# A change to a kernel

A Trainium2 kernel in raw Bass. Each change is traced through the code before it is run; then its result is given, and at the end why.

## The inputs

The reference program's inputs, by name, type and shape:

~~~text
L0_attn_X: float32 [2, 1024, 128]
L0_attn_Wq: float32 [8, 8]
L0_attn_Wk: float32 [8, 8]
L0_attn_Wv: float32 [8, 8]
L0_attn_Wo: float32 [128, 128]
L0_attn_bo: float32 [128]
L0_ffn_w_gate: float32 [128, 8]
L0_ffn_b_gate: float32 [8]
L0_ffn_W1: float32 [8, 128, 512]
L0_ffn_b1: float32 [8, 512]
L0_ffn_W2: float32 [8, 512, 128]
L0_ffn_b2: float32 [8, 128]
L1_attn_W_attn: float32 [128, 384]
L1_attn_b_attn: float32 [384]
L1_attn_W_proj: float32 [128, 128]
L1_attn_b_proj: float32 [128]
L1_attn_bias_table: float32 [32, 16]
L1_ffn_W_gate: float32 [128, 8]
L1_ffn_b_gate: float32 [8]
L1_ffn_W1: float32 [8, 128, 128]
L1_ffn_b1: float32 [8, 128]
L1_ffn_W2: float32 [8, 128, 128]
L1_ffn_b2: float32 [8, 128]
L2_attn_Wq: float32 [128, 128]
L2_attn_bq: float32 [128]
L2_attn_Wk: float32 [128, 128]
L2_attn_bk: float32 [128]
L2_attn_Wv: float32 [128, 128]
L2_attn_bv: float32 [128]
L2_attn_Wo: float32 [128, 128]
L2_attn_bo: float32 [128]
L2_ffn_w_gate: float32 [352, 128]
L2_ffn_w_up: float32 [352, 128]
L2_ffn_w_down: float32 [128, 352]
L3_attn_ln_w: float32 [128]
L3_attn_ln_b: float32 [128]
L3_attn_Wh: float32 [128, 512]
L3_attn_bh: float32 [512]
L3_attn_Wqk: float32 [128, 128]
L3_attn_bqk: float32 [128]
L3_attn_qk_w: float32 [4, 128]
L3_attn_qk_b: float32 [4, 128]
L3_attn_rel_table: float32 [32]
L3_attn_Wout: float32 [256, 128]
L3_attn_bout: float32 [128]
L3_ffn_attn_mask: bool [512, 512]
L3_ffn_Wg: float32 [128, 16]
L3_ffn_Wq: float32 [16, 128, 64]
L3_ffn_bq: float32 [16, 64]
L3_ffn_Wkv: float32 [16, 128, 128]
L3_ffn_bkv: float32 [16, 128]
L3_ffn_Wo: float32 [16, 64, 128]
L3_ffn_bo: float32 [128]
L3_ffn_ln_g: float32 [128]
L3_ffn_ln_b: float32 [128]
~~~

## The kernel

This version passes the check below. Parts that the changes do not touch are left out, as marked.

~~~python
from contextlib import ExitStack
import numpy as np
import concourse.bass as bass
from concourse import mybir
F32 = mybir.dt.float32
BF16 = mybir.dt.bfloat16
I32 = mybir.dt.int32
ALU = mybir.AluOpType
ACT = mybir.ActivationFunctionType
AX = mybir.AxisListType
P = 128
BATCH = 2
SEQ = 1024
TOK = BATCH * SEQ
NT = TOK // P
BT = SEQ // P
HEADS = 16
# ... lines 18 to 26 left out
LN_EPS = 1e-5
NEG = -1e30
# ... lines 29 to 34 stand in the diff
    def done(self, ins):
        self.n += 1
        ins.then_inc(self.sem, 1)
    def settle(self):
        if self.base is None:
            self.eng.wait_ge(self.sem, self.n)
        else:
            self.eng.wait_ge(self.sem, self.base + self.n)
    def step(self, ins):
        self.done(ins)
        self.settle()
    def enter(self, index, per_turn):
        self.start, self.turn, self.base = self.n, per_turn, index * per_turn
    def leave(self, turns):
        assert self.n - self.start == self.turn, (self.n - self.start, self.turn)
        self.n, self.base = self.start + self.turn * turns, None
def rows_bcast(ap, parts):
# ... lines 52 to 58 stand in the diff
        stats = sb("stats", [P, NT, 6])
        mv = sb("mv", [P, NT, 2])
        std = sb("std", [P, NT])
        rstd = sb("rstd", [P, NT])
        eps = sb("eps", [P, 1])
        tp = ctx.enter_context(nc.psum_tensor(f"{name}_tp", [P, 4, 4, P], F32))
        var_ready, std_ready, xn_ready, turned, copied = (
            sem(n) for n in ("var_ready", "std_ready", "xn_ready", "turned", "copied"))
        block = ctx.enter_context(nc.Block())
        @block.vector
        def _(dve):
# ... lines 70 to 74 left out
            for t in range(NT):
                last = nc.vector.bn_aggr(mv[:, t, :], stats[:, t, :])
            last.then_inc(var_ready, 1)
# ... lines 78 to 84 stand in the diff
            act.wait_ge(var_ready, 1)
            nc.scalar.activation(std[:], mv[:, :, 1], ACT.Sqrt, bias=eps[:]).then_inc(std_ready, 1)
            for g in range(NT // 4):
                act.wait_ge(turned, g + 1)
                nc.scalar.copy(S.xnT[:, g * 512:(g + 1) * 512],
                               tp[:, g].rearrange("p a b -> p (a b)")).then_inc(copied, 1)
            act.wait_ge(copied, NT // 4)
        @block.tensor
        def _(pe):
# ... lines 94 to 100 stand in the diff
        sb = lambda n, s, d=F32: ctx.enter_context(nc.sbuf_tensor(f"{name}_{n}", s, d))
        sem = lambda n: nc.alloc_semaphore(f"{name}_{n}")
# ... lines 103 to 106 left out
        ps = ctx.enter_context(nc.psum_tensor(f"{name}_ps", [P, 2, 2, 512], F32))
# ... lines 108 to 113 left out
        block = ctx.enter_context(nc.Block())
# ... lines 115 to 172 left out
        def _(pool):
            nc.gpsimd.memset(S.vo[:, 1:, :], 0.0).then_inc(v_filled, 1)
            pool.wait_ge(v_filled, 1)
            nc.gpsimd.memset(v[:, :, :, :, HD:HD + 1], 1.0).then_inc(v_filled, 1)
        @block.sync
        def _(sp):
            for i, (b, side) in enumerate(jobs):
                sp.wait_ge(split, i + 1)
                for n, pair in enumerate(PAIRS):
                    sp.dma_start(S.stack[b, :, n, side, :], parts[:, i % 2, pair[side], :]
# ... lines 183 to 189 stand in the diff
    LATE, TURN = uses.index("late"), uses.index("turn")
    LEAD = 9 if causal else 8
# ... lines 192 to 197 left out
    G = len(groups)
    STEPS = QUAD * G
# ... lines 200 to 202 left out
    with nc.cleanup_on_exit(), ExitStack() as ctx:
        sb = lambda n, s, d=F32: ctx.enter_context(nc.sbuf_tensor(f"{name}_{n}", s, d))
        sem = lambda n: nc.alloc_semaphore(f"{name}_{n}")
# ... lines 206 to 211 left out
        if weights is not None:
            blocks = weights.shape[1] // FP4 // 2
# ... lines 214 to 219 left out
        a_loaded = [sem(f"a_loaded{pr}") for pr in range(2)]
        b_loaded = [sem(f"b_loaded{buf}") for buf in range(2)]
        rows_loaded = [sem(f"rows_loaded{pr}") for pr in range(2)]
# ... lines 223 to 228 stand in the diff
        @block.sync
# ... lines 230 to 282 left out
        @block.gpsimd
# ... lines 284 to 289 stand in the diff
        def _(pe):
            def transpose_maxima(index, bank, pr):
                pe.wait_ge(m_empty, index)
                nc.tensor.transpose(mbank[0:2 * BT, bank, 0:P], negmax[:, pr, :], S.ident[:]).then_inc(m_full, 1)
# ... lines 294 to 440 left out
def project_phase(nc, S, name, w, bias, linear=None):
    BQ = HEADS // QUAD
    with nc.cleanup_on_exit(), ExitStack() as ctx:
        sb = lambda n, s, d=F32: ctx.enter_context(nc.sbuf_tensor(f"{name}_{n}", s, d))
        sem = lambda n: nc.alloc_semaphore(f"{name}_{n}")
# ... lines 446 to 451 left out
        tp = ctx.enter_context(nc.psum_tensor(f"{name}_tp", [P, 2, 512], F32))
        pr = ctx.enter_context(nc.psum_tensor(f"{name}_pr", [P, 2, 512], F32))
        o_turned, r_ready, y_ready, y_turned, copied, product, added, biased, den_ready = (
            sem(n) for n in ("o_turned", "r_ready", "y_ready", "y_turned", "copied", "product", "added", "biased",
                             "den_ready"))
        block = ctx.enter_context(nc.Block())
# ... lines 458 to 485 left out
        def _(dve):
# ... lines 487 to 489 left out
            for i in range(NT + 2):
# ... lines 491 to 509 left out
                if t >= 0:
                    dve.wait_ge(product, t + 1)
                    nc.vector.tensor_tensor(S.x[:, t, :], pr[:, t % 2, 0:P], xb[:, t, :],
                                            ALU.add).then_inc(added, 1)
        @block.scalar
        def _(act):
            for t in range(NT):
                act.wait_ge(y_turned, t + 1)
                if t >= 2:
# ... lines 519 to 524 stand in the diff
    HB = 4
    E = EXPERTS
    with nc.cleanup_on_exit(), ExitStack() as ctx:
        sb = lambda n, s, d=F32: ctx.enter_context(nc.sbuf_tensor(f"{name}_{n}", s, d))
        sem = lambda n: nc.alloc_semaphore(f"{name}_{n}")
        logit, expo, tie, pick, left, pick2, w = (
            sb(n, [P, NT, E]) for n in ("logit", "expo", "tie", "pick", "left", "pick2", "w"))
        mx = sb("mx", [P, 8, NT])
# ... lines 533 to 535 left out
        hid = sb("hid", [P, 2, MC, CH])
        prod = sb("prod", [P, 2, CH])
        total = S.vo[:, 0:TOK // SEQ, :].rearrange("p q s -> p (q s)")
        gp = ctx.enter_context(nc.psum_tensor(f"{name}_gp", [P, 512], F32))
        hp = ctx.enter_context(nc.psum_tensor(f"{name}_hp", [P, HB, 512], F32))
        yp = ctx.enter_context(nc.psum_tensor(f"{name}_yp", [P, 2, 512], F32))
        wb_loaded = [sem(f"wb_loaded{i}") for i in range(4)]
        gated, shifted, exped, w_ready, w_turned, wT_ready, w_stored, wE_loaded, h_full, h_done, y_full, y_empty, summed, summed_start, turned, added = (
            sem(n) for n in ("gated", "shifted", "exped", "w_ready", "w_turned", "wT_ready", "w_stored",
                             "wE_loaded", "h_full", "h_done", "y_full", "y_empty", "summed",
                             "summed_start", "turned", "added"))
        block = ctx.enter_context(nc.Block())
        @block.tensor
        def _(pe):
# ... lines 550 to 554 left out
            def hidden(c, e):
                for m in range(MC):
                    k = e * MC + m
                    pe.wait_ge(h_done, c * (E * MC) + (k + 1))
                    nc.tensor.matmul(hp[:, k % HB, :], w1[:, e, m * P:(m + 1) * P],
                                     S.xnT[:, bass.ds(c * CH, CH)], start=True, stop=True).then_inc(h_full, 1)
            def output(c, e):
                pe.wait_ge(h_done, c * (E * MC) + (e + 1) * MC + HB)
                pe.wait_ge(y_empty, c * E + (e + 1))
                for m in range(MC):
                    last = nc.tensor.matmul(yp[:, e % 2, :], w2[:, e, m, :], hid[:, e % 2, m, :],
                                            start=m == 0, stop=m == MC - 1)
                last.then_inc(y_full, 1)
# ... lines 568 to 581 left out
            pe.wait_ge(h_done, TOK // CH * E * MC + HB)
            pe.wait_ge(summed, E * (TOK // CH))
            for t in range(NT):
                if t >= HB:
                    pe.wait_ge(added, t - HB + 1)
                nc.tensor.matmul(hp[:, t % HB, 0:P], wE[:, t * P:(t + 1) * P], b2, start=True, stop=False)
                nc.tensor.matmul(hp[:, t % HB, 0:P], total[:, t * P:(t + 1) * P], S.ident[:],
# ... lines 589 to 597 stand in the diff
                    act.wait_ge(y_full, c * E + (e + 1))
                    for m in range(MC):
                        k = e * MC + m
                        act.wait_ge(h_full, c * (E * MC) + (k + 1))
                        nc.scalar.activation(hid[:, e % 2, m, :], hp[:, k % HB, :], ACT.Relu,
                                             bias=b1[:, k:k + 1]).then_inc(h_done, 1)
# ... lines 604 to 614 left out
            def turn(c, more):
                for e in range(E):
                    if e < 4 or more:
                        sp.wait_ge(y_empty, c * E + (e + 3))
                        load_wb(c + (e + 4) // E, (e + 4) % E)
# ... lines 620 to 623 left out
        def _(dve):
            own = Order(nc, ctx, dve, f"{name}_dve")
            logit3 = logit[:]
            def row_max(i, src):
                own.step(nc.vector.tensor_reduce(mx[:, i, :], src[:], AX.X, ALU.max))
                return mx[:, i, :].unsqueeze(2).to_broadcast([P, NT, E])
            def best(i, src, out):
                m = row_max(i, src)
                own.step(nc.vector.tensor_tensor(tie[:], src[:], m, ALU.is_ge))
                own.step(nc.vector.tensor_tensor(tie[:], tie[:], S.falling[:].unsqueeze(1).to_broadcast([P, NT, E]),
                                                 ALU.mult))
                m = row_max(i + 1, tie)
                own.step(nc.vector.tensor_tensor(out[:], tie[:], m, ALU.is_equal))
            dve.sem_inc(y_empty, 2)
# ... lines 638 to 659 stand in the diff
            dve.wait_ge(summed_start, 1)
            with dve.Fori(0, TOK // CH) as c:
                for e in range(E):
                    dve.wait_ge(y_full, c * E + (e + 3))
                    dve.wait_ge(wb_loaded[e % 4], c * 32 + (16 + 16 * (e // 4)))
                    nc.vector.tensor_tensor(prod[:, e % 2, :], yp[:, e % 2, :], wb[:, e % 4, :],
                                            ALU.mult).then_inc(y_empty, 1)
# ... lines 667 to 669 left out
                    part = total[:, bass.ds(c * CH, CH)]
# ... lines 671 to 674 left out
def linear_phase(nc, S, name, qT, state):
    with nc.cleanup_on_exit(), ExitStack() as ctx:
        sb = lambda n, s, d=F32: ctx.enter_context(nc.sbuf_tensor(f"{name}_{n}", s, d))
        sem = lambda n: nc.alloc_semaphore(f"{name}_{n}")
        z = sb("z", [P, 2, 512])
        low = sb("low", [P, 2, 512])
        expo = sb("expo", [P, 2, 512])
        k = sb("k", [P, NT, P])
        v = sb("v", [P, NT, P + 1])
        ps = ctx.enter_context(nc.psum_tensor(f"{name}_ps", [P, 2, 512], F32))
# ... lines 685 to 689 left out
        G = NT // 4
        block = ctx.enter_context(nc.Block())
# ... lines 692 to 722 left out
        def _(act):
            for i in range(2 * G):
                act.wait_ge(low_ready, i + 1)
                if i >= 2:
                    act.wait_ge(act_ready, i - 1)
                nc.scalar.activation(expo[:, i % 2, :], low[:, i % 2, :], ACT.Exp).then_inc(exp_ready, 1)
# ... lines 729 to 774 left out
def fp4_steps(nc, own, src, out, blocks, tmp):
# ... lines 776 to 778 left out
    spread = lambda a: a.unsqueeze(2).to_broadcast([P, blocks, FP4])
    u, magic = tmp["u"][:, 0:n], tmp["magic"][:, 0:n]
    inv, big = tmp["inv"][:, 0:blocks], tmp["big"][:, 0:blocks]
    own.step(V.tensor_reduce(big, wide(src), AX.X, ALU.max, apply_absolute_value=True))
# ... lines 783 to 789 left out
    rounded = V.tensor_tensor(u, u, magic, ALU.subtract)
# ... lines 791 to 794 left out
def fp4_phase(nc, S, name):
# ... lines 796 to 798 left out
    G = 2
    NG = NT // G
    with nc.cleanup_on_exit(), ExitStack() as ctx:
        sb = lambda n, s, d=F32: ctx.enter_context(nc.sbuf_tensor(f"{name}_{n}", s, d))
        sem = lambda n: nc.alloc_semaphore(f"{name}_{n}")
# ... lines 804 to 815 left out
        ps = ctx.enter_context(nc.psum_tensor(f"{name}_ps", [P, 2, 2, 512], F32))
        tp = ctx.enter_context(nc.psum_tensor(f"{name}_tp", [P, 2, 512], F32))
        po = ctx.enter_context(nc.psum_tensor(f"{name}_po", [P, 2, 512], F32))
        x_ready, turned, copied, gu, siluted, h_ready, rounded, hq_ready, h_turned, h_copied, down, added = (
            sem(n) for n in ("x_ready", "turned", "copied", "gate_up", "silu", "h_ready",
                             "rounded", "hq_ready", "h_turned", "h_copied", "down", "added"))
        block = ctx.enter_context(nc.Block())
# ... lines 823 to 897 left out
        def _(pool):
            for g in range(NG):
                pool.wait_ge(rounded, g + 1)
                if g >= 2:
                    pool.wait_ge(h_turned, G * (g - 1))
                nc.gpsimd.tensor_tensor(fp4_wide(hq[:, g % 2, :]), fp4_wide(turns[g % 2]["u"][:]),
                                        turns[g % 2]["big"][:].unsqueeze(2).to_broadcast([P, G * F // FP4, FP4]),
                                        ALU.mult).then_inc(hq_ready, 1)
# ... lines 906 to 931 left out
HIDDEN = 2 * P
def renorm_phase(nc, S, name):
    with nc.cleanup_on_exit(), ExitStack() as ctx:
        sb = lambda n, s, d=F32: ctx.enter_context(nc.sbuf_tensor(f"{name}_{n}", s, d))
        sem = lambda n: nc.alloc_semaphore(f"{name}_{n}")
        stats = sb("stats", [P, NT, 6])
        mv = sb("mv", [P, NT, 2])
        std = sb("std", [P, NT])
        rstd = sb("rstd", [P, NT])
# ... lines 941 to 944 left out
        tp = ctx.enter_context(nc.psum_tensor(f"{name}_tp", [P, 4, 4, P], F32))
        var_ready, std_ready, z_ready, zw_ready, side, turned, copied = (
            sem(n) for n in ("var_ready", "std_ready", "z_ready", "zw_ready", "side", "turned", "copied"))
        block = ctx.enter_context(nc.Block())
# ... lines 949 to 975 left out
        def _(pool):
            for g in range(NT // 4):
                s = slice(4 * g, 4 * g + 4)
                pool.wait_ge(z_ready, 4 * g + 4)
                for i, op in ((2, ALU.mult), (3, ALU.add), (4, ALU.add)):
                    src = z[:, s] if i == 2 else zg[:, s]
                    nc.gpsimd.tensor_tensor(zg[:, s], src, row(i), op).then_inc(side, 1)
                    pool.wait_ge(side, 3 * g + i - 1)
        @block.scalar
        def _(act):
            act.wait_ge(var_ready, 1)
            nc.scalar.activation(std[:], mv[:, :, 1], ACT.Sqrt, bias=eps[:]).then_inc(std_ready, 1)
            for g in range(NT // 4):
                act.wait_ge(turned, g + 1)
                nc.scalar.copy(S.xnT[:, g * 512:(g + 1) * 512],
                               tp[:, g].rearrange("p a b -> p (a b)")).then_inc(copied, 1)
            act.wait_ge(copied, NT // 4)
        @block.tensor
        def _(pe):
            for g in range(NT // 4):
                pe.wait_ge(zw_ready, g + 1)
                for t in range(4):
                    last = nc.tensor.transpose(tp[:, g, t, :], zw[:, 4 * g + t, :], S.ident[:])
                last.then_inc(turned, 1)
def gau_phase(nc, S, name):
    with nc.cleanup_on_exit(), ExitStack() as ctx:
        sb = lambda n, s, d=F32: ctx.enter_context(nc.sbuf_tensor(f"{name}_{n}", s, d))
        sem = lambda n: nc.alloc_semaphore(f"{name}_{n}")
# ... lines 1004 to 1013 left out
        gated = sb("gated", [P, 2, HIDDEN])
# ... lines 1015 to 1018 left out
        ps = ctx.enter_context(nc.psum_tensor(f"{name}_ps", [P, 2, 512], F32))
# ... lines 1020 to 1030 left out
        G = NT // 4
        affine = ((quad_q, 0), (lin_q, 1), (quad_k, 2), (lin_k, 3))
        block = ctx.enter_context(nc.Block())
        @block.sync
        def _(sp):
            sp.wait_ge(row_ready, 1)
            sp.dma_start(S.row3_dram, row[:]).then_inc(row_stored, 16)
            sp.wait_ge(row_stored, 16)
            sp.dma_start(b_rev[:], bass.AP(S.row3_dram.tensor, 0, [[1, P], [1, P]])).then_inc(rev_loaded, 16)
# ... lines 1040 to 1092 left out
            def turn(t):
                pe.wait_ge(gated_ready, t + 1)
                if t >= 2:
                    pe.wait_ge(gT_ready, t - 1)
                    pe.wait_ge(added, t - 1)
                for j in range(2):
                    last = nc.tensor.transpose(pg[:, t % 2, j * P:(j + 1) * P], gated[:, t % 2, j * P:(j + 1) * P],
                                               S.ident[:])
                last.then_inc(g_full, 1)
# ... lines 1102 to 1163 left out
            def weights(t):
                s = t % 2
                dve.wait_ge(a_full, t + 1)
                own.done(nc.vector.tensor_tensor(sim[:, s, :], pa[:, s, 0:P], biasT[:], ALU.add))
                own.step(nc.vector.tensor_tensor(lin[:, s, :], pa[:, s, P:2 * P], S.lin_mask[:], ALU.mult))
                own.step(nc.vector.scalar_tensor_tensor(sq[:, s, :], sim[:, s, :], 0.0, sim[:, s, :], ALU.max,
                                                        ALU.mult))
                if t >= 2:
                    dve.wait_ge(o_full, t - 1)
                nc.vector.tensor_tensor(amat[:, s, :], sq[:, s, :], lin[:, s, :], ALU.add).then_inc(a_ready, 1)
# ... lines 1174 to 1208 left out
def group_masks():
    i = np.arange(P)
    same = (i[:, None] // GROUP == i[None, :] // GROUP) & (i[:, None] <= i[None, :])
# ... lines 1212 to 1217 stand in the diff
    with nc.cleanup_on_exit(), ExitStack() as ctx:
        sb = lambda n, s, d=F32: ctx.enter_context(nc.sbuf_tensor(f"setup_{n}", s, d))
        sem = lambda n: nc.alloc_semaphore(f"setup_{n}")
        tall = sb("tall", [P, 3, HD])
# ... lines 1222 to 1228 stand in the diff
        brow = sb("brow", [HEADS, P + NEAR])
        brow2 = sb("brow2", [HEADS, P + NEAR])
        bparts = sb("bparts", [HEADS, PARTS, P + NEAR], BF16)
        ps = ctx.enter_context(nc.psum_tensor("setup_ps", [P, 8, 512], F32))
        consts, first, blocks, blocked, rest, zeroed, ones_set, ones_loaded, turned, copied, stored, rel_ready = (
            sem(n) for n in ("consts", "first", "blocks", "blocked", "rest", "zeroed", "ones_set",
                             "ones_loaded", "turned", "copied", "stored", "rel"))
        block = ctx.enter_context(nc.Block())
        W = P + NEAR
        small_names = ("L0_attn_Wq", "L0_attn_Wk", "L0_attn_Wv")
        square = ("L0_attn_Wo", "L2_attn_Wq", "L2_attn_Wk", "L2_attn_Wv", "L2_attn_Wo")
# ... lines 1240 to 1247 stand in the diff
        ] + [(wo[:, i, :], I[n]) for i, n in enumerate(square)]
        late = [
            (S.wa1[:], I["L1_attn_W_attn"]),
            (S.wp1[:], I["L1_attn_W_proj"]),
# ... lines 1252 to 1271 stand in the diff
            (S.table3[:], I["buckets3"]),
# ... lines 1273 to 1288 left out
        S.late = late
# ... lines 1290 to 1310 left out
        def _(pool):
            nc.gpsimd.memset(ones_row[:], 1.0).then_inc(ones_set, 1)
            for t in (S.a_still, S.a_moving, S.b_moving):
                nc.gpsimd.memset(t[:], 0.0)
        @block.scalar
        def _(act):
            act.wait_ge(ones_set, 1)
            act.wait_ge(zeroed, 1)
            for jj in range(2):
                for buf in range(2):
                    for pr in range(2):
                        act.dma_start(S.b_still[64 * jj + ROWS:64 * jj + SROWS, buf, pr, jj, :],
                                      ones_row[:]).then_inc(ones_loaded, 16)
            act.wait_ge(ones_loaded, 16 * 8)
        @block.vector
        def _(dve):
# ... lines 1327 to 1350 left out
            nc.vector.tensor_tensor(bparts[:, 2, :], brow2[:], bparts[:, 1, :], ALU.subtract).then_inc(rel_ready, 1)
            dve.wait_ge(turned, 2)
            nc.vector.tensor_copy(S.wt0[:], ps[:, 1:4, 0:P])
            nc.vector.tensor_copy(S.wot[:], ps[:, 4:8, 0:P]).then_inc(copied, 1)
            dve.wait_ge(turned, 3)
            for e in range(EXPERTS):
                nc.vector.memset(S.falling[:, e:e + 1], float(EXPERTS - e))
# ... lines 1358 to 1364 stand in the diff
        def _(pe):
            pe.wait_ge(consts, 64)
            pe.wait_ge(rel_ready, 1)
            nc.tensor.matmul(ps[0:HEADS, 0, 0:W], rel[:], table[:], start=True, stop=True).then_inc(turned, 1)
            pe.wait_ge(blocked, 1)
            pe.wait_ge(rest, 16 * len(early))
            for i in range(3):
                nc.tensor.transpose(ps[:, 1 + i, 0:P], small[:, i, :], S.ident[:])
            for i in range(4):
                last = nc.tensor.transpose(ps[:, 4 + i, 0:P], wo[:, i, :], S.ident[:])
            last.then_inc(turned, 1)
# ... lines 1376 to 1382 stand in the diff
        sb = lambda n, s, d=F32: ctx.enter_context(nc.sbuf_tensor(n, s, d))
        S = Store()
        S.x = sb("x", [P, NT, P])
        S.xn = sb("xn", [P, NT, P])
        S.xnT = sb("xnT", [P, TOK])
        S.ident = sb("ident", [P, P])
        S.anti32 = sb("anti32", [P, P])
        S.anti = sb("anti", [P, P], BF16)
        S.b_row = sb("b_row", [P, 6, P])
        S.b2col = sb("b2col", [P, 1])
        S.same_head = sb("same_head", [P, P])
        S.head_of = sb("head_of", [P, HEADS])
        S.wfp = sb("wfp", [P, 6 * P + 352])
        S.bqk_raw = sb("bqk_raw", [P, 2])
        S.bqk = sb("bqk", [P, 2])
        S.wt0 = sb("wt0", [P, 3, P])
        S.wot = sb("wot", [P, 4, P])
        S.wot4 = sb("wot4", [P, P])
# ... lines 1401 to 1408 stand in the diff
        S.lin_mask = sb("lin_mask", [P, P])
        S.table3 = sb("table3", [BUCKETS, 2 * P])
        S.rel3 = sb("rel3", [BUCKETS, 1])
        S.wh3 = sb("wh3", [P, 4 * P])
        S.wqk3 = sb("wqk3", [P, P])
        S.wo3 = sb("wo3", [P, 2, P])
        S.bh3 = sb("bh3", [P, 4 * P])
        S.col3 = sb("col3", [P, 1])
        S.row3 = sb("row3", [P, 5, P])
        S.aff3 = sb("aff3", [P, 8])
        S.row3_dram = nc.dram_tensor("row3_dram", (1, 2 * P), F32).ap()
        S.bv = S.b_row[:, 2, :]
        stack = nc.dram_tensor("stack", (BATCH, P, NP_, 2, SEQ), BF16)
        S.trow = nc.dram_tensor("trow", (BATCH * HEADS, PARTS, P + NEAR), BF16)
        S.stack = stack.ap()
        S.stack_heads = S.stack.rearrange("b (h d) n s t -> (b h) (d n) (s t)", h=HEADS)
# ... lines 1425 to 1430 left out
        S.hankel = hankel
        first_half = ctx.enter_context(ExitStack())
        early = lambda n, s, d=F32: first_half.enter_context(nc.sbuf_tensor(n, s, d))
        S.vo = early("vo", [P, NQUAD + 1, SEQ])
        S.a_still = early("a_still", [P, 2, 2, SEQ], BF16)
        S.a_moving = early("a_moving", [P, 2, SEQ], BF16)
        S.b_still = early("b_still", [P, 2, 2, 2, SEQ], BF16)
# ... lines 1438 to 1464 stand in the diff
            with nc.sbuf_tensor("q2T", [P, TOK], F32) as qT, nc.sbuf_tensor("state", [P, BATCH, P + HEADS], F32) as st:
# ... lines 1466 to 1474 left out
            def _(sp):
                sp.dma_start(out.rearrange("b (t p) c -> p (b t) c", p=P), S.x[:]).then_inc(written, 16)
                sp.wait_ge(written, 16)
LAYERS = (0, 1, 2, 3)
def kernel(**inputs):
# ... lines 1480 to 1483 left out
    given = dict(inputs)
    given.pop("L3_ffn_attn_mask")
    given["ident"] = np.eye(P, dtype=np.float32)
    given["anti"] = np.ascontiguousarray(np.eye(P, dtype=np.float32)[::-1])
    given["buckets"] = buckets()
# ... lines 1489 to 1494 stand in the diff
        arrays[f"in_{name}"] = a
        args[name] = nc.dram_tensor(f"in_{name}", a.shape, mybir.dt.from_np(a.dtype), kind="ExternalInput").ap()
# ... lines 1497 to 1500 left out
~~~

## The check

Each version is built for the chip and then run in the instruction-level simulator with its race detector on. The run must end, and the outputs must be finite and agree with the reference within bounds. A version can fail by a data race, a semaphore race, a deadlock, NaN or inf, wrong values, a read of memory that it has not written, or a refusal by the build. The simulator fills memory that was never written with NaN and refuses most reads of bytes that still belong to an earlier tile. The race detector takes semaphore waits and drains, with what follows from them, as order. Queue order serves between TensorE's matmuls and transposes, except in the row-tile case below; on another engine it does not order a compute instruction's write after an earlier compute instruction's read, whatever the distance. It also counts as data races, when nothing orders them, two engines on one PSUM bank and 32-partition quadrant, reads included; two matmuls from different row tiles of one tiling mode into one bank and quadrant; and two Pool instructions in which different Q7 cores both read or both write the same 16 partitions, the cores being counted from each operand's start partition. A wait on an engine's compute instruction covers its earlier compute instructions. Most reads of SBUF or PSUM bytes last written under another tensor's name are refused, padding included.

## Change 1, to the kernel above

~~~diff
--- before.py
+++ after.py
@@ -29,6 +29,12 @@
 BUCKETS = 32
 NEAR = 2 * P
 EXPERTS = 8
+MLP = 4
+NB = (TOK + EXPERTS * (P - 1)) // P
+ROW = P + 2
+ERW = 2 * MLP * P + MLP + P
+AHEAD = 6
+MAGIC = 1.5 * 2.0 ** 23
 class Order:
     def __init__(self, nc, ctx, eng, name):
         self.eng, self.sem, self.n, self.base = eng, nc.alloc_semaphore(name), 0, None
@@ -52,7 +58,8 @@
     return ap.rearrange("(a n) -> a n", a=1).to_broadcast([parts, ap.shape[0]])
 def column(ap):
     return ap.rearrange("(n a) -> n a", a=1)
-def norm_phase(nc, S, name):
+def norm_phase(nc, S, name, xn=None):
+    xn = S.xn if xn is None else xn
     with nc.cleanup_on_exit(), ExitStack() as ctx:
         sb = lambda n, s, d=F32: ctx.enter_context(nc.sbuf_tensor(f"{name}_{n}", s, d))
         sem = lambda n: nc.alloc_semaphore(f"{name}_{n}")
@@ -78,7 +85,7 @@
             dve.wait_ge(std_ready, 1)
             own.step(nc.vector.reciprocal(rstd[:], std[:]))
             for t in range(NT):
-                nc.vector.tensor_scalar(S.xn[:, t, :], S.x[:, t, :], mv[:, t, 0:1], rstd[:, t:t + 1],
+                nc.vector.tensor_scalar(xn[:, t, 0:P], S.x[:, t, :], mv[:, t, 0:1], rstd[:, t:t + 1],
                                         ALU.subtract, ALU.mult).then_inc(xn_ready, 1)
         @block.scalar
         def _(act):
@@ -94,7 +101,7 @@
             for g in range(NT // 4):
                 pe.wait_ge(xn_ready, 4 * g + 4)
                 for t in range(4 * g, 4 * g + 4):
-                    last = nc.tensor.transpose(tp[:, g, t % 4, :], S.xn[:, t, :], S.ident[:])
+                    last = nc.tensor.transpose(tp[:, g, t % 4, :], xn[:, t, 0:P], S.ident[:])
                 last.then_inc(turned, 1)
 def split_phase(nc, S, name, layer):
     with nc.cleanup_on_exit(), ExitStack() as ctx:
@@ -183,7 +190,7 @@
                                  ).then_inc(stored[i % 2], 16)
             for s in range(2):
                 sp.wait_ge(stored[s], 16 * NP_ * (len(jobs) // 2))
-def attention_phase(nc, S, name, causal, loads=(), weights=None):
+def attention_phase(nc, S, name, causal, loads=(), weights=None, sort=False):
     units = [(pr, qt, jj) for pr in range(2) for qt in range(BT) for jj in range(2)]
     uses = units[:2] + ["late"] + units[2:18] + ["turn"] + units[18:]
     USES = len(uses)
@@ -223,6 +230,9 @@
         zeroed, late_loaded, m_full, m_empty, part_ready, e_full, p_full, p_empty, acc_empty = (
             sem(n) for n in ("zeroed", "late_loaded", "m_full", "m_empty", "part_ready",
                              "e_full", "p_full", "p_empty", "acc_empty"))
+        if sort:
+            rows_cleared, expert_loaded, rows_sorted, sorted_loaded = (
+                sem(n) for n in ("rows_cleared", "expert_loaded", "rows_sorted", "sorted_loaded"))
         block = ctx.enter_context(nc.Block())
         a_src = S.stack_heads.rearrange("(q pr jj) r (s t) -> pr jj s q r t", pr=2, jj=2, s=2)
         b_src = S.stack_heads.rearrange("(q pr jj) r (s t) -> jj s q r pr t", pr=2, jj=2, s=2)
@@ -284,6 +294,19 @@
         def _(pool):
             for dst, src in loads:
                 pool.dma_start(dst, src).then_inc(late_loaded, 16)
+            if sort:
+                pool.dma_start(S.sorted_dram, S.empty_rows).then_inc(rows_cleared, 16)
+                for b in range(AHEAD):
+                    fetch_expert(nc, S, b).then_inc(expert_loaded, 16)
+                pool.wait_ge(rows_cleared, 16)
+                for t in range(NT):
+                    nc.gpsimd.indirect_dma_start(
+                        out=S.sorted_dram, out_offset=bass.IndirectOffsetOnAxis(ap=S.slot[:, t:t + 1], axis=0),
+                        in_=S.xr[:, t, :], in_offset=None).then_inc(rows_sorted, 16)
+                pool.wait_ge(rows_sorted, 16 * NT)
+                pool.dma_start(S.sorted[:], S.sorted_dram.rearrange("(b p) c -> p b c", p=P)).then_inc(sorted_loaded, 16)
+                pool.wait_ge(sorted_loaded, 16)
+                pool.wait_ge(expert_loaded, 16 * AHEAD)
             if loads:
                 pool.wait_ge(late_loaded, 16 * len(loads))
         @block.tensor
@@ -519,6 +542,211 @@
                     act.wait_ge(product, t - 1)
                 nc.scalar.copy(yT[:, t % 2, :], tp[:, t % 2, 0:P]).then_inc(copied, 1)
             act.wait_ge(copied, NT)
+def fetch_expert(nc, S, b):
+    return nc.gpsimd.indirect_dma_start(
+        out=S.expert[:, b % AHEAD, :], out_offset=None, in_=S.expert_rows,
+        in_offset=bass.IndirectOffsetOnAxis(ap=S.expert_at[:, b:b + 1], axis=0))
+def route_phase(nc, S, name, w_gate, gate_bias):
+    E = EXPERTS
+    with nc.cleanup_on_exit(), ExitStack() as ctx:
+        sb = lambda n, s, d=F32: ctx.enter_context(nc.sbuf_tensor(f"{name}_{n}", s, d))
+        sem = lambda n: nc.alloc_semaphore(f"{name}_{n}")
+        logit, expo, tie, pick, gain, within = (
+            sb(n, [P, NT, E]) for n in ("logit", "expo", "tie", "pick", "gain", "within"))
+        mx = sb("mx", [P, 5, NT])
+        total = sb("total", [P, P])
+        count = sb("count", [P, E])
+        blocks = sb("blocks", [P, E])
+        end = sb("end", [P, E])
+        start = sb("start", [P, E])
+        past = sb("past", [P, NB, E])
+        which = sb("which", [P, NB])
+        place = sb("place", [P, NT])
+        gp = ctx.enter_context(nc.psum_tensor(f"{name}_gp", [P, 512], F32))
+        tp = ctx.enter_context(nc.psum_tensor(f"{name}_tp", [P, 512], F32))
+        rp = ctx.enter_context(nc.psum_tensor(f"{name}_rp", [P, 512], F32))
+        gated, shifted, exped, picked, totalled, total_kept, ranked, routed = (
+            sem(n) for n in ("gated", "shifted", "exped", "picked", "totalled", "total_kept", "ranked", "routed"))
+        block = ctx.enter_context(nc.Block())
+        picks = pick[:].rearrange("p t e -> p (t e)")
+        @block.tensor
+        def _(pe):
+            for t in range(NT):
+                last = nc.tensor.matmul(gp[:, t * E:(t + 1) * E], S.xnT[:, t * P:(t + 1) * P], w_gate,
+                                        start=True, stop=True)
+            last.then_inc(gated, 1)
+            pe.wait_ge(picked, 1)
+            nc.tensor.matmul(tp[:, 0:P], picks, S.ranks[:, P:2 * P], start=True, stop=True).then_inc(totalled, 1)
+            nc.tensor.matmul(rp[:, 0:P], S.ranks[:, 0:P], picks, start=True, stop=False)
+            pe.wait_ge(total_kept, 1)
+            nc.tensor.matmul(rp[:, 0:P], total[:], S.ranks[:, 2 * P:3 * P], start=False, stop=True)
+            nc.tensor.matmul(gp[:, 0:E], total[:], S.ranks[:, 3 * P:3 * P + E], start=True, stop=True
+                             ).then_inc(ranked, 1)
+        @block.scalar
+        def _(act):
+            act.wait_ge(shifted, 1)
+            nc.scalar.activation(expo[:], logit[:], ACT.Exp).then_inc(exped, 1)
+            act.wait_ge(totalled, 1)
+            nc.scalar.copy(total[:], tp[:, 0:P]).then_inc(total_kept, 1)
+            act.wait_ge(total_kept, 1)
+        @block.vector
+        def _(dve):
+            own = Order(nc, ctx, dve, f"{name}_dve")
+            spread = lambda a: a.unsqueeze(2).to_broadcast([P, NT, E])
+            over_t = lambda a: a.unsqueeze(1).to_broadcast([P, NT, E])
+            dve.wait_ge(gated, 1)
+            own.step(nc.vector.tensor_tensor(logit[:], gp[:, 0:NT * E].rearrange("p (t e) -> p t e", e=E),
+                                             over_t(gate_bias), ALU.add))
+            own.step(nc.vector.tensor_reduce(mx[:, 0, :], logit[:], AX.X, ALU.max))
+            nc.vector.tensor_tensor(logit[:], logit[:], spread(mx[:, 0, :]), ALU.subtract).then_inc(shifted, 1)
+            dve.wait_ge(exped, 1)
+            own.step(nc.vector.tensor_reduce(mx[:, 1, :], expo[:], AX.X, ALU.max))
+            own.step(nc.vector.tensor_tensor(tie[:], expo[:], spread(mx[:, 1, :]), ALU.is_ge))
+            own.step(nc.vector.tensor_tensor(tie[:], tie[:], over_t(S.falling[:]), ALU.mult))
+            own.step(nc.vector.tensor_reduce(mx[:, 2, :], tie[:], AX.X, ALU.max))
+            nc.vector.tensor_tensor(pick[:], tie[:], spread(mx[:, 2, :]), ALU.is_equal).then_inc(picked, 1)
+            own.step(nc.vector.tensor_reduce(mx[:, 3, :], expo[:], AX.X, ALU.add))
+            own.step(nc.vector.reciprocal(mx[:, 4, :], mx[:, 3, :]))
+            nc.vector.tensor_tensor(S.xr[:, :, P], mx[:, 1, :], mx[:, 4, :], ALU.mult).then_inc(routed, 1)
+            nc.vector.tensor_copy(S.xr[:, :, P + 1], S.ranks[:, 3 * P + E:3 * P + E + NT]).then_inc(routed, 1)
+            dve.wait_ge(ranked, 1)
+            own.step(nc.vector.tensor_scalar(count[:], gp[:, 0:E], 1.0 / P, (P / 2 - 0.5) / P, ALU.mult, ALU.add))
+            own.step(nc.vector.tensor_scalar(count[:], count[:], MAGIC, None, ALU.add))
+            own.step(nc.vector.tensor_scalar(blocks[:], count[:], MAGIC, None, ALU.subtract))
+            own.step(nc.vector.tensor_copy(end[:, 0:1], blocks[:, 0:1]))
+            for e in range(1, E):
+                own.step(nc.vector.tensor_tensor(end[:, e:e + 1], end[:, e - 1:e], blocks[:, e:e + 1], ALU.add))
+            own.step(nc.vector.tensor_tensor(start[:], end[:], blocks[:], ALU.subtract))
+            own.step(nc.vector.tensor_scalar(start[:], start[:], float(P), None, ALU.mult))
+            own.step(nc.vector.tensor_tensor(within[:], rp[:, 0:P].rearrange("p (t e) -> p t e", e=E),
+                                             over_t(start[:]), ALU.add))
+            own.step(nc.vector.tensor_tensor(within[:], within[:], pick[:], ALU.mult))
+            own.step(nc.vector.tensor_reduce(place[:], within[:], AX.X, ALU.add))
+            nc.vector.tensor_copy(S.slot[:], place[:]).then_inc(routed, 1)
+            number = S.ranks[:, 3 * P + E + NT:3 * P + E + NT + NB]
+            own.step(nc.vector.tensor_tensor(past[:], number.unsqueeze(2).to_broadcast([P, NB, E]),
+                                             end[:].unsqueeze(1).to_broadcast([P, NB, E]), ALU.is_ge))
+            own.step(nc.vector.tensor_reduce(which[:], past[:], AX.X, ALU.add))
+            own.step(nc.vector.tensor_scalar(which[:], which[:], float(E - 1), float(P), ALU.min, ALU.mult))
+            own.step(nc.vector.tensor_tensor(which[:], which[:], S.ranks[:, 3 * P + E:3 * P + E + 1]
+                                             .to_broadcast([P, NB]), ALU.add))
+            nc.vector.tensor_copy(S.expert_at[:], which[:]).then_inc(routed, 1)
+            dve.wait_ge(routed, 4)
+def sparse_moe_phase(nc, S, name):
+    with nc.cleanup_on_exit(), ExitStack() as ctx:
+        sb = lambda n, s, d=F32: ctx.enter_context(nc.sbuf_tensor(f"{name}_{n}", s, d))
+        sem = lambda n: nc.alloc_semaphore(f"{name}_{n}")
+        xT = sb("xT", [P, 2, P])
+        hid = sb("hid", [P, 2, MLP, P])
+        raw = sb("raw", [P, 2, P])
+        y = sb("y", [P, 3, P])
+        token = sb("token", [P, NB], I32)
+        back = S.vo[:, 0:TOK // SEQ, :].rearrange("p q s -> p (q s)").rearrange("p (t c) -> p t c", c=P)
+        tp = ctx.enter_context(nc.psum_tensor(f"{name}_tp", [P, 2, 512], F32))
+        hp = ctx.enter_context(nc.psum_tensor(f"{name}_hp", [P, 2, 512], F32))
+        yp = ctx.enter_context(nc.psum_tensor(f"{name}_yp", [P, 2, 512], F32))
+        turned, x_ready, h_full, h_done, y_full, raw_ready, y_ready, tokens_ready, added = (
+            sem(n) for n in ("turned", "x_ready", "h_full", "h_done", "y_full", "raw_ready", "y_ready",
+                             "tokens_ready", "added"))
+        expert_loaded = [sem(f"expert_loaded{i}") for i in range(AHEAD)]
+        sent = [sem(f"sent{i}") for i in range(3)]
+        returned = [sem(f"returned{i}") for i in range(4)]
+        block = ctx.enter_context(nc.Block())
+        weights = lambda b: S.expert[:, b % AHEAD, :]
+        out = lambda b: weights(b)[:, MLP * P:2 * MLP * P]
+        bias1 = lambda b, m: weights(b)[:, 2 * MLP * P + m:2 * MLP * P + m + 1]
+        bias2 = lambda b: weights(b)[:, 2 * MLP * P + MLP:ERW]
+        @block.tensor
+        def _(pe):
+            def turn(b):
+                if b >= 2:
+                    pe.wait_ge(x_ready, b - 1)
+                nc.tensor.transpose(tp[:, b % 2, 0:P], S.sorted[:, b, 0:P], S.ident[:]).then_inc(turned, 1)
+            def hidden(b):
+                pe.wait_ge(x_ready, b + 1)
+                if b >= AHEAD:
+                    pe.wait_ge(expert_loaded[b % AHEAD], 16 * (b // AHEAD))
+                if b >= 2:
+                    pe.wait_ge(h_done, MLP * (b - 1))
+                for m in range(MLP):
+                    nc.tensor.matmul(hp[:, b % 2, m * P:(m + 1) * P], weights(b)[:, m * P:(m + 1) * P],
+                                     xT[:, b % 2, :], start=True, stop=True).then_inc(h_full, 1)
+            def output(b):
+                if b >= 2:
+                    pe.wait_ge(raw_ready, b - 1)
+                for m in range(MLP):
+                    pe.wait_ge(h_done, MLP * b + m + 1)
+                    last = nc.tensor.matmul(yp[:, b % 2, 0:P], hid[:, b % 2, m, :], out(b)[:, m * P:(m + 1) * P],
+                                            start=m == 0, stop=m == MLP - 1)
+                last.then_inc(y_full, 1)
+            turn(0)
+            turn(1)
+            hidden(0)
+            for b in range(NB):
+                if b + 2 < NB:
+                    turn(b + 2)
+                if b + 1 < NB:
+                    hidden(b + 1)
+                output(b)
+        @block.scalar
+        def _(act):
+            for b in range(NB):
+                if b >= 2:
+                    act.wait_ge(y_full, b - 1)
+                if b >= AHEAD:
+                    act.wait_ge(expert_loaded[b % AHEAD], 16 * (b // AHEAD))
+                for m in range(MLP):
+                    act.wait_ge(h_full, MLP * b + m + 1)
+                    nc.scalar.activation(hid[:, b % 2, m, :], hp[:, b % 2, m * P:(m + 1) * P], ACT.Relu,
+                                         bias=bias1(b, m)).then_inc(h_done, 1)
+        @block.vector
+        def _(dve):
+            nc.vector.tensor_copy(token[:], S.sorted[:, :, P + 1]).then_inc(tokens_ready, 1)
+            def take(b):
+                dve.wait_ge(turned, b + 1)
+                if b >= 2:
+                    dve.wait_ge(h_full, MLP * (b - 1))
+                nc.vector.tensor_copy(xT[:, b % 2, :], tp[:, b % 2, 0:P]).then_inc(x_ready, 1)
+            take(0)
+            take(1)
+            for b in range(NB):
+                if b + 2 < NB:
+                    take(b + 2)
+                dve.wait_ge(y_full, b + 1)
+                if b >= 2:
+                    dve.wait_ge(y_ready, b - 1)
+                nc.vector.tensor_tensor(raw[:, b % 2, :], yp[:, b % 2, 0:P], bias2(b), ALU.add).then_inc(raw_ready, 1)
+                dve.wait_ge(raw_ready, b + 1)
+                if b >= 3:
+                    dve.wait_ge(sent[b % 3], 16 * (b // 3))
+                nc.vector.tensor_scalar(y[:, b % 3, :], raw[:, b % 2, :], S.sorted[:, b, P:P + 1], None,
+                                        ALU.mult).then_inc(y_ready, 1)
+            for i in range(4):
+                dve.wait_ge(returned[i], 16)
+                part = slice(i * NT // 4, (i + 1) * NT // 4)
+                nc.vector.tensor_tensor(S.x[:, part, :], S.x[:, part, :], back[:, part, :], ALU.add).then_inc(added, 1)
+            dve.wait_ge(added, 4)
+        @block.gpsimd
+        def _(pool):
+            pool.wait_ge(tokens_ready, 1)
+            for b in range(NB):
+                pool.wait_ge(y_ready, b + 1)
+                nc.gpsimd.indirect_dma_start(
+                    out=S.spread_dram, out_offset=bass.IndirectOffsetOnAxis(ap=token[:, b:b + 1], axis=0),
+                    in_=y[:, b % 3, :], in_offset=None).then_inc(sent[b % 3], 16)
+                if b + AHEAD < NB:
+                    fetch_expert(nc, S, b + AHEAD).then_inc(expert_loaded[b % AHEAD], 16)
+        @block.sync
+        def _(sp):
+            for i in range(3):
+                sp.wait_ge(sent[i], 16 * ((NB - 1 - i) // 3 + 1))
+            for i in range(4):
+                part = slice(i * NT // 4, (i + 1) * NT // 4)
+                sp.dma_start(back[:, part, :],
+                             S.spread_dram[0:TOK].rearrange("(t p) c -> p t c", p=P)[:, part, :]
+                             ).then_inc(returned[i], 16)
+            for i in range(4):
+                sp.wait_ge(returned[i], 16)
 def moe_phase(nc, S, name, top, w_gate, gate_bias, w1, b1, w2, b2):
     MC = w2.shape[2]
     CH = 512
@@ -589,9 +817,6 @@
                                  start=False, stop=True).then_inc(turned, 1)
         @block.scalar
         def _(act):
-            if top == 1:
-                act.wait_ge(shifted, 1)
-                nc.scalar.activation(expo[:], logit[:], ACT.Exp).then_inc(exped, 1)
             act.sem_inc(h_done, HB)
             with act.Fori(0, TOK // CH) as c:
                 for e in range(E):
@@ -638,22 +863,11 @@
             dve.wait_ge(gated, 1)
             own.step(nc.vector.tensor_tensor(logit3, gp[:, 0:NT * E].rearrange("p (t e) -> p t e", e=E),
                                              gate_bias.unsqueeze(1).to_broadcast([P, NT, E]), ALU.add))
-            if top == 1:
-                m = row_max(0, logit)
-                nc.vector.tensor_tensor(logit3, logit3, m, ALU.subtract).then_inc(shifted, 1)
-                dve.wait_ge(exped, 1)
-                best(1, expo, pick)
-                own.step(nc.vector.tensor_reduce(mx[:, 3, :], expo[:], AX.X, ALU.add))
-                own.step(nc.vector.reciprocal(mx[:, 4, :], mx[:, 3, :]))
-                own.step(nc.vector.tensor_tensor(left[:], expo[:],
-                                                 mx[:, 4, :].unsqueeze(2).to_broadcast([P, NT, E]), ALU.mult))
-                nc.vector.tensor_tensor(w[:], left[:], pick[:], ALU.mult).then_inc(w_ready, 1)
-            else:
-                best(0, logit, pick)
-                own.step(nc.vector.scalar_tensor_tensor(left[:], pick[:], -3e38, logit3, ALU.mult, ALU.add))
-                best(2, left, pick2)
-                own.step(nc.vector.tensor_tensor(pick[:], pick[:], pick2[:], ALU.add))
-                nc.vector.tensor_tensor(w[:], logit3, pick[:], ALU.mult).then_inc(w_ready, 1)
+            best(0, logit, pick)
+            own.step(nc.vector.scalar_tensor_tensor(left[:], pick[:], -3e38, logit3, ALU.mult, ALU.add))
+            best(2, left, pick2)
+            own.step(nc.vector.tensor_tensor(pick[:], pick[:], pick2[:], ALU.add))
+            nc.vector.tensor_tensor(w[:], logit3, pick[:], ALU.mult).then_inc(w_ready, 1)
             dve.wait_ge(w_turned, 1)
             nc.vector.tensor_copy(wT[:], gp[:, P:2 * P]).then_inc(wT_ready, 1)
             nc.vector.memset(total, 0.0).then_inc(summed_start, 1)
@@ -1212,6 +1426,27 @@
     earlier = i[:, None] // GROUP < i[None, :] // GROUP
     quad = np.stack([same.astype(np.float32), np.where(same, 0.0, NEG).astype(np.float32)], axis=1)
     return np.ascontiguousarray(quad), earlier.astype(np.float32)
+def rank_tables():
+    i = np.arange(P)
+    t, e = i // EXPERTS, i % EXPERTS
+    ranks = np.zeros((P, 3 * P + EXPERTS + NT + NB), np.float32)
+    ranks[:, 0:P] = i[:, None] < i[None, :]
+    ranks[:, P:2 * P] = 1.0
+    ranks[:, 2 * P:3 * P] = (e[:, None] == e[None, :]) & (t[:, None] < t[None, :])
+    ranks[:, 3 * P:3 * P + EXPERTS] = e[:, None] == np.arange(EXPERTS)[None, :]
+    ranks[:, 3 * P + EXPERTS:3 * P + EXPERTS + NT] = i[:, None] + P * np.arange(NT)[None, :]
+    ranks[:, 3 * P + EXPERTS + NT:] = np.arange(NB)[None, :]
+    empty = np.zeros((NB * P, ROW), np.float32)
+    empty[:, P + 1] = TOK + np.arange(NB * P)
+    return ranks, empty
+def expert_rows(w1, b1, w2, b2):
+    w1, b1, w2, b2 = (np.asarray(a) for a in (w1, b1, w2, b2))
+    rows = np.zeros((EXPERTS, P, ERW), np.float32)
+    rows[:, :, 0:MLP * P] = w1
+    rows[:, :, MLP * P:2 * MLP * P] = w2.reshape(EXPERTS, MLP, P, P).transpose(0, 2, 1, 3).reshape(EXPERTS, P, MLP * P)
+    rows[:, :, 2 * MLP * P:2 * MLP * P + MLP] = b1.reshape(EXPERTS, MLP, P).transpose(0, 2, 1)
+    rows[:, :, 2 * MLP * P + MLP:] = b2[:, None, :]
+    return rows.reshape(EXPERTS * P, ERW)
 class Store:
     pass
 def setup_phase(nc, S, I):
@@ -1222,7 +1457,7 @@
         small = sb("small", [P, 3, P])
         ones_row = sb("ones_row", [2, SEQ], BF16)
         wo = sb("wo", [P, 5, P])
-        b1 = sb("b1", [5 * EXPERTS, P])
+        b1 = sb("b1", [EXPERTS, P])
         aff_rows = sb("aff_rows", [8, P])
         table = sb("table", [BUCKETS + 1, P + NEAR])
         rel = sb("rel", [BUCKETS + 1, HEADS])
@@ -1240,8 +1475,10 @@
         early = [
             (S.bqk_raw[:, 0:1], column(I["L1_attn_b_attn"][0:P])),
             (S.bqk_raw[:, 1:2], column(I["L1_attn_b_attn"][P:2 * P])),
-            (b1[0:4 * EXPERTS, :], I["L0_ffn_b1"].rearrange("e (m p) -> (e m) p", p=P)),
-            (b1[4 * EXPERTS:5 * EXPERTS, :], I["L1_ffn_b1"]),
+            (b1[:], I["L1_ffn_b1"]),
+            (S.gate_w[:, 0, :], I["L0_ffn_w_gate"]),
+            (S.gate_b[:, 0, :], rows_bcast(I["L0_ffn_b_gate"], P)),
+            (S.ranks[:], I["ranks"]),
             (S.same_head[:], I["same_head"]),
             (aff_rows[0:4, :], I["L3_attn_qk_w"]),
             (aff_rows[4:8, :], I["L3_attn_qk_b"]),
@@ -1252,20 +1489,15 @@
             (S.b_row[:, 0, :], rows_bcast(I["L0_attn_bo"], P)),
             (S.b_row[:, 1, :], rows_bcast(I["L1_attn_b_proj"], P)),
             (S.b_row[:, 2, :], rows_bcast(I["L1_attn_b_attn"][2 * P:3 * P], P)),
-            (S.gate_w[:, 0, :], I["L0_ffn_w_gate"]),
             (S.gate_w[:, 1, :], I["L1_ffn_W_gate"]),
-            (S.gate_b[:, 0, :], rows_bcast(I["L0_ffn_b_gate"], P)),
             (S.gate_b[:, 1, :], rows_bcast(I["L1_ffn_b_gate"], P)),
             (S.head_of[:], I["head_of"]),
             (S.b2col[:, 0:1], column(I["L2_attn_bq"])),
             (S.b_row[:, 3, :], rows_bcast(I["L2_attn_bk"], P)),
             (S.b_row[:, 4, :], rows_bcast(I["L2_attn_bv"], P)),
             (S.b_row[:, 5, :], rows_bcast(I["L2_attn_bo"], P)),
-            (S.w1_0[:], I["L0_ffn_W1"].rearrange("e c m -> c e m")),
-            (S.w2_0[:], I["L0_ffn_W2"].rearrange("e (m p) d -> p e m d", p=P)),
             (S.w1_1[:], I["L1_ffn_W1"].rearrange("e c m -> c e m")),
             (S.w2_1[:, :, 0, :], I["L1_ffn_W2"].rearrange("e c m -> c e m")),
-            (S.b2_0[:], I["L0_ffn_b2"]),
             (S.b2_1[:], I["L1_ffn_b2"]),
             (S.quad_mask[:], I["quad_mask"]),
             (S.lin_mask[:], I["lin_mask"]),
@@ -1358,7 +1590,7 @@
             for at, scale in ((0, 1.0), (2, 1.0 / GROUP), (4, 1.0), (6, 1.0 / GROUP)):
                 nc.vector.tensor_scalar(S.aff3[:, at:at + 2], ps[:, 0, 2 * P + at:2 * P + at + 2], scale, None,
                                         ALU.mult)
-            nc.vector.tensor_copy(S.b1[:], ps[:, 0, P:P + 5 * EXPERTS])
+            nc.vector.tensor_copy(S.b1[:], ps[:, 0, P:P + EXPERTS])
             nc.vector.tensor_copy(S.wot4[:], ps[:, 0, 0:P]).then_inc(copied, 1)
             dve.wait_ge(copied, 2)
         @block.tensor
@@ -1376,7 +1608,7 @@
             pe.wait_ge(rel_ready, 2)
             nc.tensor.transpose(ps[:, 0, 0:P], wo[:, 4, :], S.ident[:])
             nc.tensor.transpose(ps[:, 0, 2 * P:2 * P + 8], aff_rows[:], S.ident[0:8, 0:8])
-            nc.tensor.transpose(ps[:, 0, P:P + 5 * EXPERTS], b1[:], S.ident[0:5 * EXPERTS, 0:5 * EXPERTS]
+            nc.tensor.transpose(ps[:, 0, P:P + EXPERTS], b1[:], S.ident[0:EXPERTS, 0:EXPERTS]
                                 ).then_inc(turned, 1)
 def network(nc, I, out, layers=(0, 1, 2, 3)):
     with ExitStack() as ctx:
@@ -1401,8 +1633,10 @@
         S.gate_w = sb("gate_w", [P, 2, EXPERTS])
         S.gate_b = sb("gate_b", [P, 2, EXPERTS])
         S.falling = sb("falling", [P, EXPERTS])
-        S.b1 = sb("b1", [P, 5 * EXPERTS])
-        S.b2_0 = sb("b2_0", [EXPERTS, P])
+        S.b1 = sb("b1", [P, EXPERTS])
+        S.ranks = sb("ranks", [P, 3 * P + EXPERTS + NT + NB])
+        S.slot = sb("slot", [P, NT], I32)
+        S.expert_at = sb("expert_at", [P, NB], I32)
         S.b2_1 = sb("b2_1", [EXPERTS, P])
         S.w_dram = nc.dram_tensor("w_rows", (EXPERTS, TOK), F32).ap()
         S.quad_mask = sb("quad_mask", [P, 2, P])
@@ -1438,27 +1672,35 @@
         S.b_moving = early("b_moving", [P, 2, 2, SEQ], BF16)
         S.wa1 = early("wa1", [P, 3 * P])
         S.wp1 = early("wp1", [P, P])
-        S.w1_0 = early("w1_0", [P, EXPERTS, 4 * P])
-        S.w2_0 = early("w2_0", [P, EXPERTS, 4, P])
+        S.sorted_dram = nc.dram_tensor("sorted_rows", (NB * P, ROW), F32).ap()
+        S.spread_dram = nc.dram_tensor("spread_rows", (TOK + NB * P, P), F32).ap()
+        S.expert_rows = I["expert_rows"]
+        S.empty_rows = I["empty_rows"]
         S.w1_1 = early("w1_1", [P, EXPERTS, P])
         S.w2_1 = early("w2_1", [P, EXPERTS, 1, P])
+        layer0 = ctx.enter_context(ExitStack())
+        mine = lambda n, s, d=F32: layer0.enter_context(nc.sbuf_tensor(n, s, d))
+        S.xr = mine("xr", [P, NT, ROW])
+        S.expert = mine("expert", [P, AHEAD, ERW])
+        S.sorted = mine("sorted", [P, NB, ROW])
         S.wqk = [[S.wt0[:, 0, :], S.wt0[:, 1, :]], [S.wa1[:, 0:P], S.wa1[:, P:2 * P]]]
         S.wv = [S.wt0[:, 2, :], S.wa1[:, 2 * P:3 * P]]
         setup_phase(nc, S, I)
         if 0 in layers:
-            norm_phase(nc, S, "n0")
+            norm_phase(nc, S, "n0", S.xr)
+            route_phase(nc, S, "t0", S.gate_w[:, 0, :], S.gate_b[:, 0, :])
             split_phase(nc, S, "s0", 0)
-            attention_phase(nc, S, "a0", False, S.late)
+            attention_phase(nc, S, "a0", False, S.late, sort=True)
             project_phase(nc, S, "p0", S.wot[:, 0, :], S.b_row[:, 0, :])
-            moe_phase(nc, S, "m0", 1, S.gate_w[:, 0, :], S.gate_b[:, 0, :], S.w1_0, S.b1[:, 0:4 * EXPERTS],
-                      S.w2_0, S.b2_0[:])
+            sparse_moe_phase(nc, S, "m0")
+        layer0.close()
         if 1 in layers:
             norm_phase(nc, S, "n1")
             split_phase(nc, S, "s1", 1)
             attention_phase(nc, S, "a1", True, weights=S.wfp[:])
             project_phase(nc, S, "p1", S.wp1[:], S.b_row[:, 1, :])
             moe_phase(nc, S, "m1", 2, S.gate_w[:, 1, :], S.gate_b[:, 1, :], S.w1_1,
-                      S.b1[:, 4 * EXPERTS:5 * EXPERTS], S.w2_1, S.b2_1[:])
+                      S.b1[:], S.w2_1, S.b2_1[:])
         first_half.close()
         if 2 in layers:
             norm_phase(nc, S, "n2")
@@ -1489,6 +1731,9 @@
     given["buckets3"] = buckets3()
     given["quad_mask"], given["lin_mask"] = group_masks()
     given["head_of"] = np.ascontiguousarray(np.repeat(np.eye(HEADS, dtype=np.float32), HD, axis=0))
+    given["ranks"], given["empty_rows"] = rank_tables()
+    w1, b1, w2, b2 = (given.pop(f"L0_ffn_{n}") for n in ("W1", "b1", "W2", "b2"))
+    given["expert_rows"] = expert_rows(w1, b1, w2, b2)
     given["same_head"] = np.ascontiguousarray(np.kron(np.eye(HEADS), np.ones((HD, HD))).astype(np.float32))
     for name, value in given.items():
         a = np.ascontiguousarray(value)
~~~

### Trace

1. Hunks in order.
- Constants: `NB` = (2048 + 8·127)//128 = 23, `ROW` = 130, `ERW` = 1156, `AHEAD` = 6.
- `norm_phase` takes `xn`; for n0 it writes and transposes `S.xr[:, t, 0:P]`.
- `attention_phase(sort=True)`: four semaphores; Pool clears `S.sorted_dram`, fetches six experts, scatters `S.xr` by `S.slot`, loads `S.sorted`.
- New `fetch_expert`, `route_phase` (PSUM `gp`, `tp`, `rp`), `sparse_moe_phase` (PSUM `tp`, `hp`, `yp`, two banks each).
- `moe_phase` loses both `top == 1` branches.
- Host tables `ranks`, `empty_rows`, `expert_rows`.
- Setup: `b1` shrinks to 8 rows; gate 0 and `ranks` join `early`; `w1_0`, `w2_0`, `b2_0` go.
- `network`: new tensors, `layer0` stack, n0 → t0 → s0 → a0 → p0 → m0.

2. Who still reads `S.xn` in layer 0? n0 no longer writes it. `S.xn` is allocated once and n0 was its first writer. The bodies of `split_phase`, `attention_phase` and `project_phase` are largely left out. The printed lines of these phases read `S.xnT`, `S.x` and `xb`, never `S.xn`. The source of `xb` is not printed.

3. Which input does the router see? The removed call ran `moe_phase` after p0 on `S.xnT`. No printed line between n0 and m0 writes `S.xnT`: p0 copies to `yT`, and no norm call stands between p0 and m0. So the old gate read the n0 output, and `route_phase` reads the same `S.xnT`; the experts read the same values through `S.xr`. The move matches on the printed lines.

4. `route_phase`, PSUM. PE writes `gp[:, t*8:(t+1)*8]` for t = 0..15, each `start=True, stop=True`. The Trainium skill, "PSUM — Partial Sum Buffer", states that a starting matmul clears bits over its bank, not data, so earlier columns survive. DVE reads `gp` after `gated`. Can the later write `gp[:, 0:E]` meet that read? PE waits `picked`, raised after the read's `own.step`. Closed. The `rp` group: start matmul, then `start=False` on the same 128 columns; between them lies no other write to that bank. `tp` is read only by ACT after `totalled`.

5. Rank arithmetic. `tp[i, j]` = Σp `picks[p, i]`, the count of column i = (t, e). First `rp` matmul: `rp[m, i]` = Σ over p < m of `picks[p, i]`. Second: Σ over k of `total[k, m]`·(same expert, earlier tile). `gp[m, e]` = count of expert e. Blocks: n/128 + 63.5/128, rounded by `MAGIC`. n=0: 0.496 → 0; n=1: 0.504 → 1; n=128: 1.496 → 1; n=129: 1.504 → 2. This is the ceiling with no tie. Blocks sum to at most floor(3064/128) = 23, so slots stay below 2944 and are unique. `which` = min(#{end ≤ b}, 7)·128 + p, using token column 0, which equals p; at most 1023, inside `expert_rows`.

6. `route_phase`, DVE neighbours. The `shifted` write of `logit` follows two settled steps. The `picked` instruction has no `own.done`, but the next `own.step` covers it before `within` reads `pick`. `mx` planes 0..4 are each written once. `S.xr[:, :, P]` and `[:, :, P + 1]` are written here, columns 0..127 in n0: all 130 columns are written before the scatter. `routed` gets four increments and is waited at 4. `S.falling` comes from setup; `S.ranks` and gate 0 are in `early`, waited by `rest` at `16 * len(early)`. Each PSUM-reading DVE op has a single PSUM input.

7. Pool block in a0. The scatters wait `rows_cleared`; the reload waits `rows_sorted` at 256, the full total; `expert_loaded` at 96, also the total. Does the detector see sixteen unordered scatters into `S.sorted_dram` as overlapping? Their rows are disjoint by step 5. How the simulator sizes an indirect write, the Trainium skill does not say. Descriptor load: `empty_rows` to DRAM is contiguous; the reload has 2944 runs of 520 bytes on the Pool queue. The Trainium skill, "Debugging Trainium Hangs", names a 16 KiB-per-partition carveout for that queue without a count that this transfer exceeds. Padding rows hold x = 0, gain 0, token 2048 + row, below 2048 + 2944 = 4992 rows of `spread_dram`.

8. `sparse_moe_phase`, `tp` and `xT`. PE order: turn0, turn1, hidden0, turn2, hidden1, output0, turn3, … turn(b) waits `x_ready` ≥ b−1, so take(b−2) has read the bank. take(b) waits `h_full` ≥ 4(b−1): b=2 gives 4, hidden0 finished reading `xT[:, 0]`. hidden0 waits `x_ready` ≥ 1. Cycle test: take2 needs turn2 and hidden0, both before output0; take3 needs turn3 and hidden1; turn3 waits `x_ready` ≥ 2. output0 needs only ACT. No cycle through these.

9. `hp`. The write-after-read across trips: hidden(b) waits `h_done` ≥ 4(b−1), all four activations of block b−2. Closed. Within one trip: `hp` is [128, 2, 512] fp32, so `hp[:, b % 2]` is exactly one 2 KiB bank, and the four outputs `m * P:(m + 1) * P` share it on all four quadrants. For b=0 PE issues matmuls m=0..3 back to back with no wait among them, each `.then_inc(h_full, 1)`. ACT runs `act.wait_ge(h_full, MLP * b + m + 1)`: for m=0 it waits for 1 and reads columns 0..127 of bank 0. What orders that read against matmul m=1, writing columns 128..255 of that bank? ACT's wait of 1 covers matmul 0 only; PE does not wait on `h_done` inside the `m` loop. Nothing orders them. The Trainium skill, "PSUM — Partial Sum Buffer", states that a different address in the same bank and quadrant still collides, and the check counts it as a data race. The passing `moe_phase` gave each k a whole bank, `hp[:, k % HB, :]`. The pairs (ACT m=0, PE m=1..3), (1, 2..3), (2, 3) are unordered on every block, b=0 to 22.

10. Remaining places. `yp`: output(b) waits `raw_ready` ≥ b−1; DVE reads after `y_full` ≥ b+1. `hid`: ACT waits `y_full` ≥ b−1. `raw`: `y_ready` ≥ b−1. `y[:, b % 3]`: `sent` at 16·(b//3), one DMA in flight per semaphore. Refill of the expert slot waits `y_ready` ≥ b+1, which follows output(b), the activations and `bias2(b)`. SP totals: 128, 128, 112, matching 8, 8, 7 blocks. `back` aliases `S.vo` under the same name. SBUF: 32 KiB of `w1_0`/`w2_0` goes; `xr` 8320, `expert` 27744, `sorted` 11960, `ranks` 1724 bytes arrive, about 17 KB more per partition; the total cannot be formed, several sizes being left out. The removed `top == 1` waits on `shifted` and `exped` leave with their increments.

11. Weighing. Ahead of m0 stand three possibilities not shown by printed lines: a space refusal from step 10, an unwritten `S.xn` read from step 2, and the scatter footprint from step 7. The missing order in step 9 holds on every schedule, at block 0 of m0. The forecast is a data race on the `hp` bank between ACT's first Relu and PE's next hidden matmuls.

Verdict before the run: it fails with a data race (chance of passing: 7 in 100).

### Result

The version failed with a data race.

~~~text
PsumBankConflict: PSUM bank conflict (core 0): Activation READ(m0_hp) and the earlier PE WRITE(m0_hp) both use PSUM bank 2, partitions 0-31, and nothing orders them: the earlier instruction is PE instruction #1726 and engine Activation is only synchronized with PE instructions through #1723.
Prior Instruction I-3776 :  PE Matmult out=[dt.float32@m0_hp_set+384:[[1024, 128], [1, 128]]] in=[dt.float32@m0_xT_set:[[256, 128], [1, 128]], dt.float32@expert_set+384:[[6936, 128], [1, 128]]] start_tensor_calc=True stop_tensor_calc=True tile_size=(128, 128) tile_position=(0, 0)  update:S[m0_h_full]++1
Current Instruction I-4175 : ACT Activation wait:S[m0_h_full]>=1 out=[dt.float32@m0_hid_set:[[1024, 128], [1, 128]]] in=[dt.float32@m0_hp_set:[[1024, 128], [1, 128]], dt.float32@expert_set+1024:[[6936, 128], [1, 1]], 1, 0] func=ActivationFunctionType.Relu  update:S[m0_h_done]++1
~~~

## Trying a fix

Step 9 found it. ACT's read of `m0_hp` with `S[m0_h_full]>=1` is synchronized through PE #1723, block 0's m=0. The write at `m0_hp_set+384`, PE #1726, is its m=3. ACT needs the block's full count, `MLP * (b + 1)`, before its first Relu.

~~~diff
--- before.py
+++ after.py
@@ -696,6 +696,6 @@
                 if b >= AHEAD:
                     act.wait_ge(expert_loaded[b % AHEAD], 16 * (b // AHEAD))
+                act.wait_ge(h_full, MLP * (b + 1))
                 for m in range(MLP):
-                    act.wait_ge(h_full, MLP * b + m + 1)
                     nc.scalar.activation(hid[:, b % 2, m, :], hp[:, b % 2, m * P:(m + 1) * P], ACT.Relu,
                                          bias=bias1(b, m)).then_inc(h_done, 1)
~~~

`hidden(b)` issues its four matmuls without waiting for block b's Relus, so the new wait can be met and adds no cycle. It covers every write to the bank, and `MLP * (b - 1)` on `h_done` already guards its reuse two blocks later. What remains is a second fault hidden behind this one: the detector's view of the scatters into `S.spread_dram`, or values in layer 0. The printed counts agree, which makes a pass likely. Chance of passing: 82 in 100.

The patched version passed the check.

The run confirms the cause and the patched order in the simulator; the patched version was not run on a chip. The patch cures the fault: one wait covers all writers of the bank and adds no more order than the shared bank needs. It gives up overlap between a block's Relus and its later matmuls. Another place to mend is the allocation of `hp`, with one bank per output as in `moe_phase`. Keeping both halves of `hp` would then take eight banks beside the four of `tp` and `yp`, more than PSUM has. Four banks fit, but each is then rewritten on every block, so PE would also have to wait on `h_done` before each rewrite, as `moe_phase` does.

## Why change 1 failed

The rule is the check's own: two engines on one PSUM bank and quadrant need an order, whichever columns they touch. The Trainium skill, "PSUM — Partial Sum Buffer", adds that a colliding read can return wrong data, so a chip would be harmed whenever the accesses overlap in time (not run). Before the change, `moe_phase` gave each k a whole bank, `hp[:, k % HB, :]`, and PE waited on `h_done` before each rewrite.

The trace in hindsight. Step 9 decided it and holds: the reported pair is among those it listed. Step 2 misdescribes the print: no printed line of `split_phase`, `attention_phase` or `project_phase` reads `S.xnT`, and `S.x` appears there only as an output. That none of them reads `S.xn` is true.

Steps 2 and 3 rested on left-out bodies. Step 7 left open how the simulator sizes an indirect write, and step 10 could not form the SBUF total. The patched version keeps all of this unchanged and passes. In the simulator, then, the build fits, no unwritten `S.xn` is read, the scatters raise no race, and the outputs agree with the reference within bounds.

To carry over. When several matmul outputs are packed as column slices of one PSUM bank and another engine evacuates them slice by slice, check that each read is ordered against every matmul that writes the same bank and quadrant: either the read waits for the matmul, or the matmul waits for the read. Otherwise give each slice its own bank.
